# Projection spread for the first group as full-height masked matmuls, scratch buffers re-split to make room, and new Tensor Engine durations in the planner

A Trainium2 kernel in Tile, reviewed for correctness before it was run.

## The reference

~~~python
import numpy as np
import jax
import jax.numpy as jnp
def _softmax(x, axis=-1):
    return jax.nn.softmax(x, axis=axis)
def _gelu(x):
    return jax.nn.gelu(x, approximate=True)
def _silu(x):
    return jax.nn.silu(x)
def _sigmoid(x):
    return jax.nn.sigmoid(x)
def _layernorm(x, axis=-1, eps=1e-05):
    m = jnp.mean(x, axis=axis, keepdims=True)
    v = jnp.var(x, axis=axis, keepdims=True)
    return (x - m) / jnp.sqrt(v + eps)
def _scatter_add(tgt, idx, src, axis=0):
    return tgt.at[idx].add(src)
def _segment_sum(src, seg, n):
    return jax.ops.segment_sum(src, seg, n)
kernel_name = 'mk_cond_resid_d1_seqx_r2_855ae6'
def setup_inputs(seed: int=0):
    np.random.seed(seed)
    _w = jnp.asarray
    def _rec_inputs():
        import jax
        import jax.numpy as jnp
        _rk = jax.random.key(seed)
        x = -0.000125 + 0.9999 * jax.random.normal(jax.random.fold_in(_rk, 1), (8, 512, 1024), jnp.float32)
        _lenS = 512 - jax.random.randint(jax.random.fold_in(_rk, 7), (8,), 0, max(1, 512 // 4) + 1, jnp.int32)
        _lenS2 = 512 - jax.random.randint(jax.random.fold_in(_rk, 8), (8,), 0, max(1, 512 // 4) + 1, jnp.int32)
        cond_2048 = 7.82532e-05 + 0.0100527 * jax.random.normal(jax.random.fold_in(_rk, 11), (8, 1024), jnp.float32)
        return (x, cond_2048)
    x, cond_2048 = _rec_inputs()
    def _L0_cond_setup():
        import jax, jax.numpy as jnp
        import numpy as np
        NUM_BLOCKS = 8
        NUM_LAYERS = 4
        EPS = 1e-06
        key = jax.random.key(seed)
        ks = jax.random.split(key, 6)
        B, S, H = (4, 2048, 1024)
        inputs = jax.random.normal(ks[0], (B, S, H), dtype=jnp.float32)
        query_vectors = jax.random.normal(ks[1], (NUM_LAYERS, H), dtype=jnp.float32) * 0.01
        lim = float(np.sqrt(6.0 / (H + H)))
        Wk = jax.random.uniform(ks[2], (H, H), minval=-lim, maxval=lim, dtype=jnp.float32)
        Wo = jax.random.uniform(ks[3], (H, H), minval=-lim, maxval=lim, dtype=jnp.float32)
        rms_weight = jnp.ones((H,), dtype=jnp.float32)
        ln_gamma = jnp.ones((H,), dtype=jnp.float32)
        ln_beta = jnp.zeros((H,), dtype=jnp.float32)
        return {'inputs': inputs, 'layer_idx': 1, 'rms_weight': rms_weight, 'query_vectors': query_vectors, 'Wk': Wk, 'Wo': Wo, 'ln_gamma': ln_gamma, 'ln_beta': ln_beta}
    _L0_cond_all = _L0_cond_setup()
    _L0_cond_in = {k: v for k, v in _L0_cond_all.items() if k in ('rms_weight', 'Wk', 'Wo', 'ln_gamma', 'ln_beta')}
    del _L0_cond_all
    return {'x': x, 'cond_2048': cond_2048, 'L0_cond_rms_weight': _L0_cond_in['rms_weight'], 'L0_cond_Wk': _L0_cond_in['Wk'], 'L0_cond_Wo': _L0_cond_in['Wo'], 'L0_cond_ln_gamma': _L0_cond_in['ln_gamma'], 'L0_cond_ln_beta': _L0_cond_in['ln_beta']}
def reference(x, cond_2048, L0_cond_rms_weight, L0_cond_Wk, L0_cond_Wo, L0_cond_ln_gamma, L0_cond_ln_beta):
    import jax
    import jax.numpy as jnp
    def _L0_cond_ref(inputs, layer_idx, rms_weight, query_vectors, Wk, Wo, ln_gamma, ln_beta):
        import jax, jax.numpy as jnp
        import numpy as np
        NUM_BLOCKS = 8
        NUM_LAYERS = 4
        EPS = 1e-06
        B, S, H = inputs.shape
        block_size = max(1, S // NUM_BLOCKS)
        n_blocks = S // block_size
        block_repr = inputs.reshape(B, n_blocks, block_size, H).sum(axis=2)
        keys = jnp.einsum('bnh,kh->bnk', block_repr, Wk)
        rms = jnp.sqrt(jnp.mean(keys * keys, axis=-1, keepdims=True) + EPS)
        keys = keys / rms * rms_weight
        q = query_vectors[layer_idx]
        scores = jnp.einsum('bnh,h->bn', keys, q)
        attn = jax.nn.softmax(scores, axis=-1)
        attended = jnp.einsum('bn,bnh->bh', attn, block_repr)
        attended = jnp.broadcast_to(attended[:, None, :], (B, S, H))
        proj = jnp.einsum('bsh,kh->bsk', attended, Wo)
        x = inputs + proj
        mu = jnp.mean(x, axis=-1, keepdims=True)
        var = jnp.mean((x - mu) ** 2, axis=-1, keepdims=True)
        out = (x - mu) / jnp.sqrt(var + EPS) * ln_gamma + ln_beta
        return out
    x = x + _L0_cond_ref(x, 1, L0_cond_rms_weight, cond_2048, L0_cond_Wk, L0_cond_Wo, L0_cond_ln_gamma, L0_cond_ln_beta)
    return x
~~~

## The kernel before

This version failed with a data race:

~~~text
PsumBankConflict: PSUM bank conflict (core 0): PE WRITE(pb0_748) and the earlier PE WRITE(pb0_748) both use PSUM bank 0, partitions 0-31, and nothing orders them: the earlier instruction is PE instruction #288 and engine PE is only synchronized with PE instructions through #267. PSUM collision: two Tensor Engine matmuls from different row tiles (stationary operands at SBUF partitions 0 and 32, tiling mode 32x128) write the same PSUM bank quadrant (partitions 0-127 and 0-127) without ordering. The PE array runs different row tiles of one tiling mode concurrently; on trn2 this is NRT error 1004 (PSUM_COLLISION) at 4 or more fp32 columns per matmul and silently wrong sums at 1-2 columns. Order the two with a semaphore wait, or put them on different banks. (neuron-cc's scheduler fences such pairs, in a pass concourse does not run; Tile serializes the accesses to each PSUM bank.)
Prior Instruction I-749 :  PE Matmult wait:S[DVE_49]>=43 out=[dt.float32@pb0_748_set:[[1024, 128], [1, 128]]] in=[dt.float32@pr0_728_set:[[256, 32], [1, 128]], dt.float32@spread2_83_set:[[128, 32], [1, 128]]] start_tensor_calc=True stop_tensor_calc=True tile_size=(32, 128) tile_position=(0, 0) 
Current Instruction I-750 :  PE Matmult out=[dt.float32@pb0_748_set+256:[[1024, 128], [1, 128]]] in=[dt.float32@pr0_728_set+8192:[[256, 32], [1, 128]], dt.float32@spread2_83_set+4096:[[128, 32], [1, 128]]] start_tensor_calc=True stop_tensor_calc=True tile_size=(32, 128) tile_position=(32, 0) 
~~~

~~~python
from contextlib import ExitStack
import concourse.bass as bass
import concourse.tile as tile
from concourse import mybir
from concourse._compat import with_exitstack
F32 = mybir.dt.float32
BF16 = mybir.dt.bfloat16
AF = mybir.ActivationFunctionType
ALU = mybir.AluOpType
AX = mybir.AxisListType
P = 128
EPS = 1e-6
BIG = 1e30
LAYER = 1
NBLK = 8
GROUPS = (2, 2, 4)
SLOTS = {"x": 13, "A": 2, "big": 3, "s": 2, "lt": 2, "pr": 1, "tab": 2, "blkT": 1,
         "bss": 1, "sm": 1, "sk": 1}
LOADS = "w00 w01 x00 x01 x02 x03 w02 w03 w10 w11 w12 w13"
WARM = 12
FORMS = "eyy"
STATS = "D" * 16
SUMS = "GVPGPPVVGGGGVVPP"
EVAC = "DAAD" * 4
TURN = "AD" * 8
FILL = (90.0, 0.7)
KINDS = "GGADFRFR" + "ADGPFR" * 4
UNITS = [[(2, "P")] * 2, [(2, "P")] * 2, [(2, "P")] * 4]
LAT = 0.15
EARLY = 0.3
ATT = (1000, 44, 60, 76)
PITCH = 2.45
class Buf:
    def __init__(self, fam, shape, dtype, name, turn=None):
        self.fam, self.shape, self.dtype, self.name, self.turn = fam, shape, dtype, name, turn
        self.users, self.slot, self.t = [], None, None
class Step:
    def __init__(self, name, eng, dur, fn, after, bufs, early, tail):
        self.name, self.eng, self.dur, self.fn = name, eng, dur, fn
        self.after, self.bufs, self.early, self.tail = list(after), list(bufs), early, tail
        self.next, self.due, self.start, self.end, self.fix, self.cap = [], 1e9, None, None, None, 1e9
class Plan:
    def __init__(self, slots):
        self.steps, self.slots = [], dict(slots)
    def add(self, name, eng, dur, fn, after=(), bufs=(), early=0.0, tail=0.0):
        s = Step(name, eng, dur, fn, [a for a in after if a is not None], bufs, early, tail)
        for a in s.after:
            a.next.append(s)
        for b in s.bufs:
            b.users.append(s)
        self.steps.append(s)
        return s
    def order(self):
        for s in reversed(self.steps):
            for n in s.next:
                s.due = min(s.due, n.due - n.dur - n.early - LAT - s.tail)
        rank = {s: min(s.due - s.dur, s.cap) if s.fix is None else s.fix for s in self.steps}
        waiting = {s: len(s.after) for s in self.steps}
        free = {e: 0.0 for e in ("PE", "ACT", "DVE", "POOL", "SP")}
        room = {f: list(range(n)) for f, n in self.slots.items()}
        left = {}
        ready = [s for s in self.steps if not waiting[s]]
        at = {s: 0.0 for s in ready}
        running, done, now = [], [], 0.0
        turns = {}
        for b in {b: None for s in self.steps for b in s.bufs}:
            if b.turn is not None:
                turns.setdefault(b.fam, []).append(b.turn)
        def fits(s):
            need = {}
            for b in s.bufs:
                if b.slot is None:
                    need[b.fam] = need.get(b.fam, 0) + 1
                    if b.turn is not None and b.turn > min(turns[b.fam]):
                        return False
            return all(len(room[f]) >= n for f, n in need.items())
        while len(done) < len(self.steps):
            for r in sorted([r for r in running if r.end + r.tail <= now + 1e-9], key=lambda r: r.end):
                running.remove(r)
                for b in r.bufs:
                    left[b] -= 1
                    if not left[b]:
                        room[b.fam].append(b.slot)
            moved = True
            while moved:
                moved = False
                for e in free:
                    if free[e] > now + 1e-9:
                        continue
                    can = [
                        s for s in ready
                        if s.eng == e and at[s] <= now + 1e-9
                        and fits(s)
                    ]
                    if not can:
                        continue
                    s = min(can, key=lambda s: rank[s])
                    for b in s.bufs:
                        if b.slot is None:
                            b.slot = room[b.fam].pop(0)
                            if b.turn is not None:
                                turns[b.fam].remove(b.turn)
                            left[b] = len(b.users)
                    ready.remove(s)
                    if e == "SP" and not any(d.eng == e for d in done):
                        s.dur += 3.6
                    s.start, s.end = now, now + s.dur
                    free[e] = s.end
                    running.append(s)
                    done.append(s)
                    moved = True
                    for n in s.next:
                        waiting[n] -= 1
                        lag = 0.05 if n.eng == e and e != "SP" else LAT + s.tail
                        at[n] = max(at.get(n, 0.0), s.end + lag)
                        if not waiting[n]:
                            ready.append(n)
            later = [t for t in free.values() if t > now + 1e-9] + [at[s] for s in ready if at[s] > now + 1e-9]
            later += [r.end + r.tail for r in running if r.end + r.tail > now + 1e-9]
            if not later:
                assert len(done) == len(self.steps), [s.name for s in ready][:20]
                break
            now = min(later)
        return done
@with_exitstack
def block_attn_resid_kernel(
    ctx: ExitStack,
    tc: tile.TileContext,
    x: bass.AP,
    cond: bass.AP,
    rms_w: bass.AP,
    wk: bass.AP,
    wo: bass.AP,
    gamma: bass.AP,
    beta: bass.AP,
    out: bass.AP,
):
    nc = tc.nc
    B, S, H = x.shape
    HC = H // P
    QU = H // 4
    HF = QU // 2
    RT = 2
    VEC = 2
    RS = 7
    assert sum(GROUPS) == B
    const = ctx.enter_context(tc.tile_pool(name="const", bufs=1))
    flow = ctx.enter_context(tc.tile_pool(name="flow", bufs=1))
    ps = ctx.enter_context(tc.tile_pool(name="ps", bufs=1, space=bass.MemoryType.PSUM))
    ctx.enter_context(tc.manual_schedule())
    plan = Plan(SLOTS)
    def flat(t):
        return t.rearrange("p a b -> p (a b)")
    def buf(fam, shape, name, dtype=F32, turn=None):
        return Buf(fam, shape, dtype, name, turn)
    def T(b):
        if b.t is None:
            pool = ps if b.fam in ("big", "s") else flow
            b.t = pool.tile(b.shape, b.dtype, tag=f"{b.fam}_{b.slot}", name=b.name)
        return b.t
    def fixed(shape, name, dtype=F32):
        return const.tile(shape, dtype, tag=name, name=name)
    xf = x.rearrange("b s h -> (b s) h")
    of = out.rearrange("b s h -> (b s) h")
    groups, at = [], 0
    for n, g in enumerate(GROUPS):
        lo, hi = at * S, (at + g) * S
        groups.append(dict(
            n=n, g=g, rows=4 * g, first=4 * at,
            x_v=xf[lo:hi].rearrange("(p t r) h -> t p r h", p=P, r=RT),
            out_v=of[lo:hi].rearrange("(p t r) h -> t p r h", p=P, r=RT),
        ))
        at += g
    sizes = sorted(set(GROUPS))
    GR, BR = 30, 31
    ident = fixed([P, P], "ident")
    diag4 = fixed([P, 32], "diag4")
    gbq = fixed([P, QU], "gbq")
    qw = fixed([P, QU], "qw")
    gam = fixed([P, H], "gam")
    junk = fixed([P, H], "junk", BF16)
    eps_t = fixed([P, 1], "eps_t")
    half_t = fixed([P, 4 * RT], "half_t")
    dots = [G for G in groups if FORMS[G["n"]] == "e"]
    gamq = {g == 4: fixed([P, QU], f"gamq{g}") for g in {G["g"] for G in dots}}
    own = {g: fixed([P, g], f"own{g}") for g in {G["g"] for G in dots}}
    for G in dots:
        G["xs"] = fixed([P, G["rows"], 4], f"xs{G['n']}")
        G["pst"] = fixed([P, 2], f"pst{G['n']}")
    bnt = fixed([P, 2, 6], "bnt")
    junkd = fixed([P, H], "junkd", BF16)
    pickgb = fixed([P, 2, P], "pickgb") if 4 in sizes else None
    b_v = Buf("A", [P, 4, QU], F32, "wq")
    b_w = Buf("A", [P, 6, P], F32, "wide")
    wq = lambda i: T(b_v)[:, i, :]
    blk = {g: fixed([P, 32], f"blk{g}") for g in sizes}
    direct = sorted({G["g"] for G in groups if not G["n"] or G in dots})
    spread = {g: fixed([P, P], f"spread{g}") for g in direct}
    band = {g: fixed([P, P], f"band{g}") for g in sorted({G["g"] for G in groups[1:] if G not in dots})}
    pick = {g: fixed([P, 2, P], f"pick{g}") for g in sizes}
    far = {g: fixed([P, 32], f"far{g}") for g in sizes}
    stat = {
        k: [fixed([P, RT, 2, 32], f"stat{k[0]}{k[1]}_{i}") for i in range(2)]
        for k in sorted({(FORMS[G["n"]], G["g"]) for G in groups})
    }
    rise = fixed([P, 2 * QU], "rise")
    wkT = fixed([P, HC, H], "wkT")
    woT = fixed([P, HC, H], "woT")
    pool = nc.gpsimd
    def keep(v, pattern, base, mult, op=ALU.is_ge, fill=0.0):
        pool.affine_select(out=v, in_=v, pattern=pattern, compare_op=op, fill=fill, base=base, channel_multiplier=mult)
    def within(v, steps, base, width, fill=0.0):
        keep(v, steps, base, 1, fill=fill)
        keep(v, [[-s, n] for s, n in steps], width - 1 - base, -1, fill=fill)
    def spots(v, pattern, base, fill=1.0):
        keep(v, pattern, base, 1, ALU.not_equal, fill)
    def c_first():
        pool.memset(T(b_v), 0.0)
        pool.memset(gbq, 0.0)
        pool.memset(ident, 0.0)
        spots(ident, [[-1, P]], 0)
    def c_blk(g):
        pool.memset(blk[g], 1.0)
        within(blk[g], [[-16 // g, 32]], 0, 16 // g)
    def c_small():
        pool.memset(eps_t, EPS)
        pool.memset(half_t, -0.5)
        pool.memset(diag4, 0.0)
        for j in range(4):
            spots(diag4, [[-1, 32]], -32 * j)
        pool.memset(T(b_w), 0.0)
        for i, base in ((4, 0), (5, -GR)):
            spots(T(b_w)[:, i, :].rearrange("p (j m) -> p j m", j=4), [[-32, 4], [0, 32]], base)
        spots(T(b_w)[:, 0:4, :], [[-32, 4], [0, P]], -GR)
    def c_far(g):
        pool.memset(far[g], 0.0)
        for j in range(4):
            lo = far[g][32 * j : 32 * j + 32, : NBLK * g].rearrange("p (b n) -> p b n", n=NBLK)
            within(lo, [[-8, g], [0, NBLK]], 0, 8, fill=-BIG)
    def c_spread(g):
        pool.memset(spread[g], 1.0)
        for j in range(4):
            lo = spread[g][32 * j : 32 * j + 32].rearrange("p (m i) -> p m i", m=g)
            within(lo, [[-8, g], [0, P // g]], 0, 8)
    def c_band(g):
        pool.memset(band[g], 0.0)
        for h in range(2):
            lo = band[g][32 * h : 32 * h + 32].rearrange("p (m i) -> p m i", m=g)
            spots(lo, [[-1, g], [0, P // g]], -VEC)
    def c_pick(g):
        pool.memset(pick[g], 0.0)
        for k in range(2):
            v = pick[g][:, k, :].rearrange("p (r i m) -> p r i m", r=2, i=2)
            u = v[:, :, :, VEC : VEC + g]
            pool.memset(u, 1.0)
            within(u, [[0, 2], [-64, 2], [-8, g]], -32 * k, 8)
            if g == 4:
                pool.memset(pickgb[:, k, :], 0.0)
                v = pickgb[:, k, :].rearrange("p (r i m) -> p r i m", r=2, i=2)
            spots(v[:, :, :, 0:1], [[0, 2], [-64, 2], [0, 1]], -32 * k - GR, fill=-1.0 / H)
            spots(v[:, :, :, 1:2], [[0, 2], [-64, 2], [0, 1]], -32 * k - BR)
    def c_stat(form, g):
        if form == "e":
            pool.memset(own[g], 1.0)
            within(own[g], [[-(P // g), g]], 0, P // g)
        for t in stat[form, g]:
            pool.memset(t, 0.0)
            pool.memset(t[:, :, :, 1:2], 1.0)
            if form == "y":
                v = t[:, :, :, VEC : VEC + g]
                pool.memset(v, -1.0)
                within(v, [[0, RT], [0, 2], [-(P // g), g]], 0, P // g)
    def c_rise():
        pool.memset(rise, 0.0)
        for j in range(4):
            spots(rise[32 * j : 32 * j + 32, :], [[0, 2 * QU]], -1)
    first = plan.add("c_first", "POOL", 1.0, c_first, bufs=[b_v])
    c_b = {g: plan.add(f"c_blk{g}", "POOL", 0.5, lambda g=g: c_blk(g)) for g in sizes}
    small = plan.add("c_small", "POOL", 3.0, c_small, bufs=[b_w])
    c_f = {g: plan.add(f"c_far{g}", "POOL", 1.5, lambda g=g: c_far(g)) for g in sizes}
    c_p = {g: plan.add(f"c_pick{g}", "POOL", 1.5, lambda g=g: c_pick(g)) for g in sizes}
    c_sp = {g: plan.add(f"c_spread{g}", "POOL", 2.0, lambda g=g: c_spread(g)) for g in spread}
    c_bd = {g: plan.add(f"c_band{g}", "POOL", 0.6, lambda g=g: c_band(g)) for g in band}
    c_st = {k: plan.add(f"c_stat{k[0]}{k[1]}", "POOL", 1.2, lambda k=k: c_stat(*k)) for k in stat}
    def quarters(v):
        return v.rearrange("(j k) -> j k", j=4)
    def rows(t, k):
        return t.rearrange("(j m) c -> m j c", m=32)[k]
    def load_vectors():
        nc.scalar.dma_start(out=rows(wq(0), 0), in_=quarters(cond[LAYER]))
        nc.scalar.dma_start(out=rows(wq(1), 0), in_=quarters(rms_w))
        nc.scalar.dma_start(out=rows(gbq, GR), in_=quarters(gamma))
        nc.scalar.dma_start(out=rows(gbq, BR), in_=quarters(beta))
        nc.scalar.preload_act_table_set("natural_log_exp_and_others")
    vec = plan.add("vec", "ACT", 3.0, load_vectors, [first], [b_v], tail=2.0)
    c_ri = plan.add("c_rise", "POOL", 3.2, c_rise)
    def load_rise():
        v = rise.rearrange("(r i m) c -> m r i c", r=RT, i=2)[RS]
        for r in range(RT):
            nc.scalar.dma_start(out=v[r], in_=gamma.rearrange("(i c) -> i c", i=2))
    ri_ok = plan.add("rise", "ACT", 0.3, load_rise, [c_ri], tail=2.0)
    rate = 2.45
    stage, xt = {}, {}
    loads = [(c[0], int(c[1]), int(c[2])) for c in LOADS.split()]
    loads += [("x", G["n"], t) for G in groups[1:] for t in range(G["rows"] // RT)]
    prev = None
    for kind, n, t in loads:
        b = buf("x", [P, RT, H], f"{kind}{n}_{t}")
        if kind == "w":
            src = (wk, wo)[n].rearrange("(q r f p) h -> f q p r h", q=2, r=2, f=2, p=P)[t // 2, t % 2]
        else:
            src = groups[n]["x_v"][t]
        prev = plan.add(
            f"ld_{kind}{n}_{t}", "SP", rate, lambda b=b, src=src: nc.sync.dma_start(out=T(b), in_=src),
            [], [b], tail=1.8,
        )
        prev.fix = len(xt) + len(stage) - 1000
        (stage if kind == "w" else xt)[n, t] = (b, prev)
    qb = plan.add("qrow", "DVE", 0.45, lambda: nc.vector.tensor_tensor(wq(2), wq(0), wq(1), ALU.mult), [vec], [b_v])
    b_q = buf("s", [P, QU], "pq")
    s = plan.add("pq", "PE", 0.7, lambda: nc.tensor.matmul(T(b_q), T(b_w)[:, 4, :], wq(2), start=True, stop=True), [qb, small], [b_q, b_v, b_w])
    qw_ok = plan.add("qw", "DVE", 0.4, lambda: nc.vector.tensor_copy(qw, T(b_q)), [s], [b_q])
    b_g = buf("big", [P, 4, QU], "pgam")
    def spread_gamma():
        for j in range(4):
            nc.tensor.matmul(T(b_g)[:, j, :], T(b_w)[:, j, :], gbq, start=True, stop=True)
    s = plan.add("pgam", "PE", 2.6, spread_gamma, [vec, small], [b_g, b_w])
    gam_ok = plan.add("gam", "ACT", 1.05, lambda: nc.scalar.copy(gam, flat(T(b_g))), [s], [b_g])
    b_h = buf("s", [P, QU], "pgq")
    s = plan.add("pgq", "PE", 0.7, lambda: nc.tensor.matmul(T(b_h), T(b_w)[:, 5, :], gbq, start=True, stop=True), [vec, small], [b_h, b_w])
    gamq_ok = {}
    for k in gamq:
        gamq_ok[k] = plan.add(f"gamq{k}", "ACT", 0.4, lambda k=k: nc.scalar.copy(gamq[k], T(b_h)), [s], [b_h])
    if False in gamq:
        def gamq_ends():
            for j in range(4):
                keep(gamq[False][32 * j : 32 * j + 32, :], [[0, QU]], GR - 1, -1, fill=1.0)
        gamq_ok[False] = plan.add("gamq1", "POOL", 1.6, gamq_ends, [gamq_ok[False]])
    b_u = buf("big", [P, 4, P], "unread")
    def warm():
        for i in range(WARM):
            nc.tensor.matmul(T(b_u)[:, i % 4, :], ident, ident, start=True, stop=True)
    if WARM:
        plan.add("warm", "PE", 4.6, warm, [first], [b_u])
    turned = {}
    def turn(which, s):
        sb, ld = stage[which, s]
        wT = (wkT, woT)[which].rearrange("p c (q f k) -> p c q f k", q=4, f=2)
        parts = []
        for h4 in range(2):
            pt = buf("big", [P, 4, RT * P], f"pt{which}_{s}_{h4}")
            def go(h4=h4, pt=pt):
                for c in range(4):
                    for r in range(RT):
                        nc.tensor.transpose(
                            T(pt)[:, c, r * P : (r + 1) * P], T(sb)[:, r, bass.ts(4 * h4 + c, P)], ident
                        )
            how = EVAC[8 * which + 2 * s + h4]
            def evac(h4=h4, pt=pt, how=how):
                dst = wT[:, 4 * h4 : 4 * h4 + 4, 2 * (s % 2) : 2 * (s % 2) + 2, s // 2, :]
                src = T(pt).rearrange("p c (r k) -> p c r k", r=RT)
                (nc.scalar.copy if how == "A" else nc.vector.tensor_copy)(dst, src)
            a = plan.add(f"tr{which}_{s}_{h4}", "PE", 1.04, go, [ld, first], [sb, pt])
            parts.append(plan.add(
                f"ev{which}_{s}_{h4}", {"A": "ACT", "D": "DVE"}[how], {"A": 1.0, "D": 1.2}[how], evac, [a], [pt]
            ))
        turned[which, s] = parts
    for which in range(2):
        for s in range(4):
            turn(which, s)
    wk_ok = [p for s in range(4) for p in turned[0, s]]
    y_done = {}
    def attention(G):
        n, g, early = G["n"], G["g"], 2.0
        NB = NBLK * g
        def add(*a, **k):
            st = plan.add(*a, early=EARLY, **k)
            st.cap = ATT[n]
            return st
        bs = buf("s", [P, QU], f"bs{n}")
        nt = G["rows"] // RT
        last = groups[n - 1]["pc_ok"] if n else None
        for t in range(nt):
            xb, ld = xt[n, t]
            parts = [lambda xb=xb, r=r: T(xb)[:, r, :] for r in range(RT)]
            src = xb
            how = SUMS[G["first"] // RT + t]
            if how != "P":
                src = buf("A", [P, H], f"two{n}_{t}")
                def both(xb=xb, src=src, e=pool if how == "G" else nc.vector):
                    e.tensor_tensor(T(src), T(xb)[:, 0, :], T(xb)[:, 1, :], ALU.add)
                ld = add(f"two{n}_{t}", "POOL" if how == "G" else "DVE", 2.37 if how == "G" else 1.15, both, [ld], [xb, src])
                parts = [lambda src=src: T(src)]
            def sums(t=t, parts=parts):
                for r, part in enumerate(parts):
                    for j in range(4):
                        nc.tensor.matmul(
                            T(bs)[32 * j : 32 * j + 32, :], blk[g], part()[:, bass.ts(j, QU)],
                            start=(t == 0 and r == 0), stop=(t == nt - 1 and r == len(parts) - 1),
                        )
            last = add(f"bs{n}_{t}", "PE", 0.525 * len(parts), sums, [ld, c_b[g], last], [bs, src])
        bss = buf("bss", [P, QU], f"bss{n}")
        a = add(f"bss{n}", "ACT", 0.4, lambda: nc.scalar.copy(T(bss), T(bs)), [last], [bs, bss])
        pblk = buf("s", [P, 2, P], f"pblk{n}")
        def to_columns():
            for c in range(2):
                nc.tensor.transpose(T(pblk)[:, c, :], T(bss)[:, bass.ts(c, P)], ident)
        a = add(f"pblk{n}", "PE", 0.42, to_columns, [a, first], [pblk, bss])
        blkT = buf("blkT", [P, 2, 4, 32], f"blkT{n}")
        cols = add(
            f"blkT{n}", "DVE", 0.45,
            lambda: nc.vector.tensor_copy(T(blkT).rearrange("p c j m -> p (c j m)"), flat(T(pblk))), [a], [pblk, blkT],
        )
        def product(dst, wT, qs, lo, hi, cs=(0, HC)):
            for c in range(*cs):
                for j in qs:
                    nc.tensor.matmul(
                        dst[32 * j : 32 * j + 32, lo:hi], T(blkT)[:, c % 2, c // 2, :],
                        wT[:, c, j * QU + lo : j * QU + hi], start=(c == 0), stop=(c == HC - 1),
                    )
        keys = buf("s", [P, QU], f"keys{n}")
        parts = ((0, HF, (0, HC), (0, 1)), (HF, QU, (0, HC), (2, 3)))
        if n:
            parts = [(0, QU, (2 * i, 2 * i + 2), range(4)) for i in range(4)]
        k = None
        for i, (lo, hi, cs, need) in enumerate(parts):
            k = add(
                f"keys{n}_{i}", "PE", 3.88 / len(parts),
                lambda lo=lo, hi=hi, cs=cs: product(T(keys), wkT, range(4), lo, hi, cs),
                [cols, k, *(p for s in need for p in turned[0, s])], [keys, blkT],
            )
        sm = buf("sm", [P, 68], f"sm{n}")
        sk = buf("sk", [P, 2], f"sk{n}")
        ss = lambda: T(sm)[:, 0:1]
        rk = lambda: T(sm)[:, 1 : 1 + NB]
        lv = lambda: T(sm)[:, 33 : 33 + NB]
        wc = lambda: T(sk)[:, 1:2]
        a1 = add(
            f"kss{n}", "ACT", 0.6,
            lambda: nc.scalar.activation(junk[:, :QU], T(keys), AF.Square, accum_out=ss()), [k], [keys, sm],
        )
        a2 = add(
            f"kq{n}", "DVE", 0.55,
            lambda: nc.vector.scalar_tensor_tensor(
                junkd[:, :QU], T(keys), 1.0, qw, ALU.mult, ALU.mult, accum_out=T(sk)[:, 0:1]
            ), [k, qw_ok], [keys, sk],
        )
        pc = buf("s", [P, 4, 32], f"pc{n}")
        row = lambda i: T(pc)[:, i, :NB]
        one = lambda i: T(pc)[:, 3, i : i + 1]
        def over_partitions():
            nc.tensor.matmul(row(0), ss().to_broadcast([P, P]), diag4[:, :NB], start=True, stop=True)
            nc.tensor.matmul(row(1), T(sk)[:, 0:1].to_broadcast([P, P]), diag4[:, :NB], start=True, stop=False)
            nc.tensor.matmul(row(1), ident, far[g][:, :NB], start=False, stop=True)
        pc_ok = add(f"pc{n}", "PE", 0.82, over_partitions, [a1, a2, small, c_f[g]], [pc, sm, sk])
        G["pc_ok"] = pc_ok
        def rms():
            nc.scalar.activation(lv(), row(0), AF.Ln, bias=eps_t, scale=1.0 / H)
            nc.scalar.activation(rk(), lv(), AF.Exp, scale=-0.5)
        a = add(f"rk{n}", "ACT", 0.5, rms, [pc_ok], [pc, sm])
        def scores():
            nc.vector.scalar_tensor_tensor(row(2), row(1), -1.0, rk(), ALU.mult, ALU.mult)
            nc.vector.tensor_reduce(T(sk)[:, 0:1], row(2), AX.X, ALU.min)
        a = add(f"sc{n}", "DVE", 0.4, scores, [a], [pc, sm, sk])
        a = add(
            f"ex{n}", "ACT", 0.4,
            lambda: nc.scalar.activation(row(0), row(2), AF.Exp, bias=T(sk)[:, 0:1], scale=-1.0, accum_out=one(16)),
            [a], [pc, sk],
        )
        def weights():
            nc.vector.reciprocal(one(17), one(16))
            nc.vector.scalar_tensor_tensor(
                row(1), row(0), one(17), diag4[:, :NB], ALU.mult, ALU.mult, accum_out=wc()
            )
        w_ok = add(f"wt{n}", "DVE", 0.5, weights, [a], [pc, sk])
        V = buf("s", [P, QU], f"V{n}")
        pr = buf("pr", [P, QU], f"pr{n}")
        pb = buf("big", [P, 4, QU], f"pb{n}")
        ptab = buf("s", [P, 2, QU], f"ptab{n}")
        tab = buf("tab", [P, 2 * QU], f"tab{n}")
        G["pb"], G["tab"] = pb, tab
        def scaled(lo, hi):
            if g == 4:
                nc.vector.tensor_scalar(T(pr)[:, lo:hi], T(V)[:, lo:hi], wc(), None, ALU.mult)
            else:
                nc.vector.scalar_tensor_tensor(
                    T(pr)[:, lo:hi], T(V)[:, lo:hi], wc(), gbq[:, lo:hi], ALU.mult, ALU.add
                )
        def spread_out(lo, hi):
            for j in range(4):
                r = slice(32 * j, 32 * j + 32)
                nc.tensor.matmul(T(pb)[:, j, lo:hi], spread[g][r, :], T(pr)[r, lo:hi], start=True, stop=True)
        def spread_tab():
            for h in range(2):
                r = slice(32 * h, 32 * h + 32)
                nc.tensor.matmul(flat(T(pb)[:, 2 * h : 2 * h + 2, :]), band[g][r, :], T(tab)[r, :], start=True, stop=True)
        v = None
        ends = []
        if n == 0:
            c = None
            for f in range(2):
                v = add(
                    f"V{n}_{f}", "PE", 1.94, lambda f=f: product(T(V), woT, range(4), f * HF, f * HF + HF),
                    [cols, c, pc_ok, *turned[1, 2 * f], *turned[1, 2 * f + 1]], [V, blkT],
                )
                c = add(f"pr{n}_{f}", "DVE", 0.35, lambda f=f: scaled(f * HF, f * HF + HF), [v, w_ok, vec], [V, pr, sk])
                ends.append(add(
                    f"pb{n}_{f}", "PE", 1.16, lambda f=f: spread_out(f * HF, f * HF + HF), [c, c_sp[g]], [pb, pr]
                ))
        else:
            wo_ok = [p for s in range(4) for p in turned[1, s]]
            for q in range(4):
                v = add(
                    f"V{n}_{q}", "PE", 0.97,
                    lambda q=q: product(T(V), woT, range(4), 0, QU, (2 * q, 2 * q + 2)), [cols, pc_ok, v, *wo_ok], [V, blkT],
                )
            c = add(f"pr{n}", "DVE", 0.45, lambda: scaled(0, QU), [v, w_ok, vec], [V, pr, sk])
            if G in dots:
                ends = [add(f"pb{n}", "PE", 1.85, lambda: spread_out(0, QU), [c, c_sp[g]], [pb, pr])]
        rows_of = pr
        if G in dots:
            rows_of = buf("bss", [P, QU], f"prg{n}")
            c = add(
                f"prg{n}", "POOL", 0.65, lambda: pool.tensor_tensor(T(rows_of), T(pr), gamq[g == 4], ALU.mult),
                [c, gamq_ok[g == 4]], [rows_of, pr],
            )
        def table():
            for k in range(2):
                nc.tensor.matmul(T(ptab)[:, k, :], pick[g][:, k, :], T(rows_of), start=True, stop=g < 4)
                if g == 4:
                    nc.tensor.matmul(T(ptab)[:, k, :], pickgb[:, k, :], gbq, start=False, stop=True)
        a = add(f"ptab{n}", "PE", 1.05 if g < 4 else 2.0, table, [c, c_p[g]], [ptab, rows_of])
        G["tab_ok"] = add(f"tab{n}", "ACT", 0.6, lambda: nc.scalar.copy(T(tab), flat(T(ptab))), [a], [ptab, tab])
        if n and G not in dots:
            ends = [add(f"pb{n}", "PE", 1.12, spread_tab, [G["tab_ok"], c_bd[g]], [pb, tab])]
        G["pb_ok"] = ends
        if G in dots:
            pst = G["pst"]
            def spread_stats():
                for h in range(2):
                    nc.vector.bn_stats(out=bnt[:, h, :], in_=flat(T(pb)[:, 2 * h : 2 * h + 2, :]))
                nc.vector.bn_aggr(out=pst, in_=bnt)
                nc.vector.tensor_scalar(pst[:, 1:2], pst[:, 1:2], EPS, None, ALU.add)
            G["pst_ok"] = add(f"pst{n}", "DVE", 1.7, spread_stats, ends, [pb])
    used = {k: 0 for k in stat}
    last_use = {}
    def unit(G, tiles, how):
        n, g = G["n"], G["g"]
        add = plan.add
        NU = RT * len(tiles)
        k0 = G["first"] + RT * tiles[0]
        sums = fixed([P, 5, NU], f"sum{k0}")
        one_ok = add(f"one{k0}", "POOL", 0.1, lambda: pool.memset(sums[:, 4, :], 1.0))
        at = lambda i: (xt[n, tiles[i // RT]][0], i % RT)
        X = lambda i: T(at(i)[0])[:, at(i)[1], :]
        sq, ys = [], []
        if G in dots:
            dotted(G, tiles, how, sums, X, one_ok)
            return
        for i in range(NU):
            xb, ld = xt[n, tiles[i // RT]]
            y = add(
                f"y{k0 + i}", "DVE", 1.15,
                lambda i=i: nc.vector.scalar_tensor_tensor(
                    X(i), X(i), 1.0, flat(T(G["pb"])), ALU.mult, ALU.add, accum_out=sums[:, 0, i : i + 1]
                ), [ld, *G["pb_ok"]], [xb, G["pb"]],
            )
            ys.append(y)
            sq.append(add(
                f"sq{k0 + i}", "ACT", 1.27,
                lambda i=i: nc.scalar.activation(
                    junk, X(i), AF.Square, bias=sums[:, 0, i : i + 1], scale=-float(H),
                    accum_out=sums[:, 1, i : i + 1],
                ), [y], [xb],
            ))
        def std():
            v = sums
            if how == "P":
                pool.tensor_scalar(v[:, 2, :], v[:, 1, :], 1.0 / H**3, EPS, ALU.mult, ALU.add)
                pool.tensor_tensor(v[:, 3, :], v[:, 2, :], half_t[:, :NU], ALU.pow)
            else:
                nc.scalar.activation(v[:, 2, :], v[:, 1, :], AF.Ln, bias=eps_t, scale=1.0 / H**3)
                nc.scalar.activation(v[:, 3, :], v[:, 2, :], AF.Exp, scale=-0.5)
        if how == "P":
            rs = add(f"std{k0}", "POOL", 1.3 if NU > 2 else 1.0, std, [*sq, small], [])
        else:
            rs = add(f"std{k0}", "ACT", 0.45, std, [*sq, small], [])
        for t in tiles:
            pair(G, t, sums, RT * (t - tiles[0]), ys, rs, one_ok)
    def dotted(G, tiles, how, sums, X, one_ok):
        add = plan.add
        n, xs, pst = G["n"], G["xs"], G["pst"]
        NU = RT * len(tiles)
        i0 = RT * tiles[0]
        k0 = G["first"] + i0
        mean, var = xs[:, i0 : i0 + NU, 0], xs[:, i0 : i0 + NU, 1]
        dot = []
        for t in range(len(tiles)):
            xb, ld = xt[n, tiles[t]]
            two = range(RT * t, RT * t + RT)
            if STATS[(k0 + RT * t) // RT] == "D":
                def moments(i):
                    for h in range(2):
                        nc.vector.bn_stats(out=bnt[:, h, :], in_=X(i)[:, bass.ts(h, 2 * QU)])
                    nc.vector.bn_aggr(out=xs[:, i0 + i, 0:2], in_=bnt)
                ok = [add(f"xs{k0 + i}", "DVE", 1.5, lambda i=i, f=moments: f(i), [ld], [xb]) for i in two]
            else:
                ok = []
                for i in two:
                    v = xs[:, i0 + i, :]
                    a = add(
                        f"xa{k0 + i}", "ACT", 1.27,
                        lambda i=i, v=v: nc.scalar.activation(junk, X(i), AF.Identity, accum_out=v[:, 2:3]), [ld], [xb],
                    )
                    ok.append(add(
                        f"xb{k0 + i}", "ACT", 1.27,
                        lambda i=i, v=v: nc.scalar.activation(
                            junk, X(i), AF.Square, bias=v[:, 2:3], scale=-float(H), accum_out=v[:, 3:4]
                        ), [a], [xb],
                    ))
                def moments(i):
                    nc.scalar.mul(xs[:, i0 + i : i0 + i + RT, 0], xs[:, i0 + i : i0 + i + RT, 2], 1.0 / H)
                    nc.scalar.mul(xs[:, i0 + i : i0 + i + RT, 1], xs[:, i0 + i : i0 + i + RT, 3], 1.0 / H**3)
                ok = [add(f"xs{k0 + RT * t}", "ACT", 0.45, lambda t=t, f=moments: f(RT * t), ok)]
            for i in two:
                dot.append(add(
                    f"y{k0 + i}", "DVE", 1.15,
                    lambda i=i: nc.vector.scalar_tensor_tensor(
                        junkd, X(i), xs[:, i0 + i, 0:1], flat(T(G["pb"])), ALU.subtract, ALU.mult,
                        accum_out=sums[:, 0, i : i + 1],
                    ), [*ok, *G["pb_ok"]], [xb, G["pb"]],
                ))
        def gather():
            v = sums
            pool.tensor_scalar(v[:, 1, :], v[:, 0, :], 2.0 / H, pst[:, 1:2], ALU.mult, ALU.add)
            pool.tensor_tensor(v[:, 1, :], v[:, 1, :], var, ALU.add)
            pool.tensor_scalar(v[:, 0, :], mean, pst[:, 0:1], float(H), ALU.add, ALU.mult)
        def std():
            v = sums
            if how == "P":
                pool.tensor_tensor(v[:, 3, :], v[:, 1, :], half_t[:, :NU], ALU.pow)
            else:
                nc.scalar.activation(v[:, 2, :], v[:, 1, :], AF.Ln)
                nc.scalar.activation(v[:, 3, :], v[:, 2, :], AF.Exp, scale=-0.5)
        a = add(f"va{k0}", "POOL", 0.65, gather, [*dot, G["pst_ok"], small], [])
        if how == "P":
            rs = add(f"std{k0}", "POOL", 1.0, std, [a], [])
        else:
            rs = add(f"std{k0}", "ACT", 0.45, std, [a], [])
        for t in tiles:
            pair(G, t, sums, RT * (t - tiles[0]), None, rs, one_ok)
    def pair(G, t, sums, o, ys, rs, one_ok):
        n, g = G["n"], G["g"]
        xb, ld = xt[n, t]
        k0 = G["first"] + RT * t
        add = plan.add
        X = lambda r: T(xb)[:, r, :]
        sg = (FORMS[n], g)
        i = used[sg] % 2
        used[sg] += 1
        st = stat[sg][i]
        seen = (lambda r: ld) if G in dots else (lambda r: ys[o + r])
        def means():
            v = sums[:, :, o : o + RT]
            pool.tensor_tensor(
                st[:, :, :, 0 : RS + 1 : RS],
                v[:, 0:5:4, :].rearrange("p f r -> p r f").unsqueeze(2).to_broadcast([P, RT, 2, 2]),
                v[:, 3, :].unsqueeze(2).unsqueeze(3).to_broadcast([P, RT, 2, 2]), ALU.mult,
            )
            if G in dots:
                for h in range(2):
                    pool.tensor_tensor(
                        st[:, :, h, VEC : VEC + g], v[:, 3, :].unsqueeze(2).to_broadcast([P, RT, g]),
                        own[g].unsqueeze(1).to_broadcast([P, RT, g]), ALU.mult,
                    )
        a = add(f"mu{k0}", "POOL", 0.65 if G in dots else 0.25, means, [rs, one_ok, c_st[sg], last_use.get((sg, i))], [])
        pl = buf("s", [P, P], f"pl{k0}")
        a = add(
            f"pl{k0}", "PE", 0.35,
            lambda: nc.tensor.transpose(T(pl), st.rearrange("p r i k -> p (r i k)"), ident), [a], [pl],
        )
        last_use[sg, i] = a
        lt = buf("lt", [P, P], f"lt{k0}")
        if TURN[k0 // RT] == "A":
            lt_ok = add(f"lt{k0}", "ACT", 0.27, lambda: nc.scalar.copy(T(lt), T(pl)), [a], [pl, lt])
        else:
            lt_ok = add(f"lt{k0}", "DVE", 0.25, lambda: nc.vector.tensor_copy(T(lt), T(pl)), [a], [pl, lt])
        kinds = KINDS[k0 : k0 + RT]
        C = [buf("big", [P, 2, 2 * QU], f"C{k0 + r}", turn=k0 + r) for r in range(RT)]
        A = [buf("A", [P, H], f"A{k0 + r}", turn=k0 + r) for r in range(RT)]
        two = buf("x", [P, RT, H], f"AA{k0}")
        fin = [row(G, t, r, kinds[r], X, xb, sums[:, 3, o + r : o + r + 1], rs, lt, lt_ok, seen(r), C[r], A[r], two) for r in range(RT)]
        if k0 + RT == S * B // P:
            for r in range(RT):
                add(
                    f"st{k0 + r}", "SP", rate / 2, lambda r=r: nc.sync.dma_start(out=G["out_v"][t][:, r], in_=X(r)),
                    [fin[r]], [xb], tail=1.8,
                ).due = 60.0 + PITCH * (k0 + 1 + r)
            return
        add(
            f"st{k0}", "SP", rate, lambda: nc.sync.dma_start(out=G["out_v"][t], in_=T(xb)), fin, [xb], tail=1.8,
        ).due = 60.0 + PITCH * (k0 + 2)
    def row(G, t, r, kind, X, xb, scale, rs, lt, lt_ok, seen, C, A, two):
        n = G["n"]
        k = G["first"] + RT * t + r
        add = plan.add
        at_A = lambda: T(A)
        if kind == "G" and G in dots:
            A = two
            at_A = lambda: T(two)[:, r, :]
        need = [lt_ok, G["tab_ok"]]
        blocks = [slice(32 * (2 * r + h), 32 * (2 * r + h) + 32) for h in range(2)]
        def factor(out):
            nc.scalar.activation(out, gam, AF.Identity, bias=1.0, scale=scale)
        def outer(rhs, start=True, stop=True):
            for h in range(2):
                nc.tensor.matmul(T(C)[:, h, :], T(lt)[blocks[h], :], rhs[blocks[h], :], start=start, stop=stop)
        def whole(start, stop):
            for h in range(2):
                nc.tensor.matmul(T(C)[:, h, :], ident, X(r)[:, bass.ts(h, 2 * QU)], start=start, stop=stop)
        if kind in "AP":
            a = add(f"A{k}", "ACT", 1.05, lambda: factor(at_A()), [rs, gam_ok], [A])
            m = add(f"m{k}", "POOL", 2.37, lambda: pool.tensor_tensor(X(r), X(r), at_A(), ALU.mult), [a], [A, xb])
        elif kind == "G":
            m = add(f"m{k}", "POOL", 2.37, lambda: pool.tensor_tensor(at_A(), X(r), gam, ALU.mult), [seen, gam_ok], [A, xb])
            need.append(add(f"I{k}", "PE", 1.9, lambda: whole(True, False), [seen, *G["pb_ok"]], [C, xb]))
        else:
            if kind == "D":
                a = add(f"A{k}", "ACT", 1.05, lambda: factor(flat(T(C))), [rs, gam_ok], [C])
            else:
                a = add(f"A{k}", "PE", 0.57, lambda: outer(rise), [lt_ok, ri_ok], [C, lt])
            m = add(f"m{k}", "DVE", 1.15, lambda: nc.vector.tensor_tensor(X(r), X(r), flat(T(C)), ALU.mult), [a], [C, xb])
            need.append(m)
        c = add(f"C{k}", "PE", 0.57, lambda: outer(T(G["tab"]), kind != "G", kind not in "PR"), need, [C, lt, G["tab"]])
        if kind in "PR":
            a = add(f"I{k}", "PE", 1.9, lambda: whole(False, True), [m, c], [C, xb])
            return add(f"f{k}", "ACT", 1.05, lambda: nc.scalar.copy(X(r), flat(T(C))), [a], [C, xb])
        if kind == "G":
            return add(
                f"f{k}", "DVE", 1.15,
                lambda: nc.vector.scalar_tensor_tensor(X(r), at_A(), scale, flat(T(C)), ALU.mult, ALU.add),
                [c, m], [C, A, xb],
            )
        return add(
            f"f{k}", "DVE", 1.15, lambda: nc.vector.tensor_tensor(X(r), X(r), flat(T(C)), ALU.add), [c, m], [C, xb]
        )
    for G in groups:
        attention(G)
        at = 0
        for n, how in UNITS[G["n"]]:
            unit(G, list(range(at, at + n)), how)
            at += n
        assert at * RT == G["rows"]
    done = plan.order()
    full, free = 0.0, {}
    for s in done:
        if s.eng == "PE":
            if s.name[:2] in ("pl", "C1", "C2", "C3") and s.start > FILL[0]:
                b = s.bufs[0]
                ready = max(full, free.get((b.fam, b.slot), 0.0))
                for i in range(int(FILL[1] * (s.start - ready - 0.2) / 0.2)):
                    to = T(b)[:, 0, :P] if b.fam == "big" else T(b)
                    nc.tensor.matmul(to, ident, ident, start=True, stop=True)
            full = s.end
        for b in s.bufs:
            free[b.fam, b.slot] = max(free.get((b.fam, b.slot), 0.0), s.end)
        s.fn()
    block_attn_resid_kernel.plan = done
_INS = [
    "x", "cond_2048", "L0_cond_rms_weight", "L0_cond_Wk", "L0_cond_Wo", "L0_cond_ln_gamma", "L0_cond_ln_beta",
]
_OUTS = [((8, 512, 1024), "float32")]
def kernel(**inputs):
    import numpy as _np
    import concourse.bacc as _bacc
    import concourse.tile as _tile
    from concourse import mybir as _mybir
    from concourse.bass_utils import run_bass_kernel_spmd as _run
    nc = _bacc.Bacc("TRN2", target_bir_lowering=False, num_devices=1)
    arrays, args = {}, []
    for name in _INS:
        a = _np.ascontiguousarray(inputs[name])
        arrays[f"in_{name}_dram"] = a
        args.append(nc.dram_tensor(f"in_{name}_dram", a.shape, _mybir.dt.from_np(a.dtype), kind="ExternalInput").ap())
    for i, (shape, dtype) in enumerate(_OUTS):
        dt = _mybir.dt.from_np(_np.dtype(dtype))
        args.append(nc.dram_tensor(f"out_{i}_dram", shape, dt, kind="ExternalOutput").ap())
    with _tile.TileContext(nc) as tc:
        block_attn_resid_kernel(tc, *args)
    r = _run(nc, [arrays], core_ids=[0])
    got = tuple(r.results[0][f"out_{i}_dram"] for i in range(len(_OUTS)))
    return got[0]
~~~

## The change

The spread of the projected rows over the 128 token partitions used four 32-row slices of the stationary and moving operands, and two row tiles met in one PSUM bank. The new version gives `spread` one 128-row mask per quarter, so every matmul contracts all 128 partitions and zeros drop the other quarters. The added SBUF is paid for by shrinking `junkd` to `QU` columns and letting the wide dot product write its unused result to `junk`. The planner's durations for the rank-32 products rise to 1.0 so that the emitted order matches their cost.

~~~diff
--- before.py
+++ after.py
@@ -187,16 +187,16 @@
     for G in dots:
         G["xs"] = fixed([P, G["rows"], 4], f"xs{G['n']}")
         G["pst"] = fixed([P, 2], f"pst{G['n']}")
     bnt = fixed([P, 2, 6], "bnt")
-    junkd = fixed([P, H], "junkd", BF16)
+    junkd = fixed([P, QU], "junkd", BF16)
     pickgb = fixed([P, 2, P], "pickgb") if 4 in sizes else None
     b_v = Buf("A", [P, 4, QU], F32, "wq")
     b_w = Buf("A", [P, 6, P], F32, "wide")
     wq = lambda i: T(b_v)[:, i, :]
     blk = {g: fixed([P, 32], f"blk{g}") for g in sizes}
     direct = sorted({G["g"] for G in groups if not G["n"] or G in dots})
-    spread = {g: fixed([P, P], f"spread{g}") for g in direct}
+    spread = {g: fixed([P, 4, P], f"spread{g}") for g in direct}
     band = {g: fixed([P, P], f"band{g}") for g in sorted({G["g"] for G in groups[1:] if G not in dots})}
     pick = {g: fixed([P, 2, P], f"pick{g}") for g in sizes}
     far = {g: fixed([P, 32], f"far{g}") for g in sizes}
     stat = {
@@ -238,11 +238,9 @@
             lo = far[g][32 * j : 32 * j + 32, : NBLK * g].rearrange("p (b n) -> p b n", n=NBLK)
             within(lo, [[-8, g], [0, NBLK]], 0, 8, fill=-BIG)
     def c_spread(g):
         pool.memset(spread[g], 1.0)
-        for j in range(4):
-            lo = spread[g][32 * j : 32 * j + 32].rearrange("p (m i) -> p m i", m=g)
-            within(lo, [[-8, g], [0, P // g]], 0, 8)
+        within(spread[g].rearrange("p j (m i) -> p j m i", m=g), [[-32, 4], [-8, g], [0, P // g]], 0, 8)
     def c_band(g):
         pool.memset(band[g], 0.0)
         for h in range(2):
             lo = band[g][32 * h : 32 * h + 32].rearrange("p (m i) -> p m i", m=g)
@@ -441,9 +439,9 @@
         )
         a2 = add(
             f"kq{n}", "DVE", 0.55,
             lambda: nc.vector.scalar_tensor_tensor(
-                junkd[:, :QU], T(keys), 1.0, qw, ALU.mult, ALU.mult, accum_out=T(sk)[:, 0:1]
+                junkd, T(keys), 1.0, qw, ALU.mult, ALU.mult, accum_out=T(sk)[:, 0:1]
             ), [k, qw_ok], [keys, sk],
         )
         pc = buf("s", [P, 4, 32], f"pc{n}")
         row = lambda i: T(pc)[:, i, :NB]
@@ -487,10 +485,9 @@
                     T(pr)[:, lo:hi], T(V)[:, lo:hi], wc(), gbq[:, lo:hi], ALU.mult, ALU.add
                 )
         def spread_out(lo, hi):
             for j in range(4):
-                r = slice(32 * j, 32 * j + 32)
-                nc.tensor.matmul(T(pb)[:, j, lo:hi], spread[g][r, :], T(pr)[r, lo:hi], start=True, stop=True)
+                nc.tensor.matmul(T(pb)[:, j, lo:hi], spread[g][:, j, :], T(pr)[:, lo:hi], start=True, stop=True)
         def spread_tab():
             for h in range(2):
                 r = slice(32 * h, 32 * h + 32)
                 nc.tensor.matmul(flat(T(pb)[:, 2 * h : 2 * h + 2, :]), band[g][r, :], T(tab)[r, :], start=True, stop=True)
@@ -625,9 +622,9 @@
             for i in two:
                 dot.append(add(
                     f"y{k0 + i}", "DVE", 1.15,
                     lambda i=i: nc.vector.scalar_tensor_tensor(
-                        junkd, X(i), xs[:, i0 + i, 0:1], flat(T(G["pb"])), ALU.subtract, ALU.mult,
+                        junk, X(i), xs[:, i0 + i, 0:1], flat(T(G["pb"])), ALU.subtract, ALU.mult,
                         accum_out=sums[:, 0, i : i + 1],
                     ), [*ok, *G["pb_ok"]], [xb, G["pb"]],
                 ))
         def gather():
@@ -727,12 +724,12 @@
         else:
             if kind == "D":
                 a = add(f"A{k}", "ACT", 1.05, lambda: factor(flat(T(C))), [rs, gam_ok], [C])
             else:
-                a = add(f"A{k}", "PE", 0.57, lambda: outer(rise), [lt_ok, ri_ok], [C, lt])
+                a = add(f"A{k}", "PE", 1.0, lambda: outer(rise), [lt_ok, ri_ok], [C, lt])
             m = add(f"m{k}", "DVE", 1.15, lambda: nc.vector.tensor_tensor(X(r), X(r), flat(T(C)), ALU.mult), [a], [C, xb])
             need.append(m)
-        c = add(f"C{k}", "PE", 0.57, lambda: outer(T(G["tab"]), kind != "G", kind not in "PR"), need, [C, lt, G["tab"]])
+        c = add(f"C{k}", "PE", 1.0, lambda: outer(T(G["tab"]), kind != "G", kind not in "PR"), need, [C, lt, G["tab"]])
         if kind in "PR":
             a = add(f"I{k}", "PE", 1.9, lambda: whole(False, True), [m, c], [C, xb])
             return add(f"f{k}", "ACT", 1.05, lambda: nc.scalar.copy(X(r), flat(T(C))), [a], [C, xb])
         if kind == "G":
~~~

## The check

The check is the build for the chip, then a run in the instruction-level simulator with its race detector on. The run must end, and the outputs must be finite and agree with the reference within bounds. The ways it can end:

A. it passes
B. a data race: two accesses to the same memory (SBUF, PSUM or DRAM) that nothing orders, a PSUM bank conflict among them
C. a semaphore race: a wait that different increments can meet, or an increment or clear that is not ordered with a wait and can change what the wait sees
D. deadlock or hang: instructions wait on each other for ever, whether the build finds the cycle, the simulator stops, or the run times out
E. NaN or inf turns up in an output or on the way
F. wrong values: finite, but they differ from the reference by more than the check allows
G. a read of memory that was never written or still holds another tile's data, or an access out of bounds
H. the build refuses the kernel: no space, an operand or instruction that the hardware rules do not allow, or a check of the builder such as low-precision accumulation
I. the chip stops the program with an error

## The review, before the run

**The reported conflict.** `pb` is [P, 4, 256] fp32, so j=0,1 share one bank and j=2,3 the next. `spread_out` now multiplies `spread[g][:, j, :]` by `T(pr)[:, lo:hi]`, both on 128 partitions. All four matmuls are therefore full-height and no row tiles remain there.

**Mask.** The two selects keep p-32j-8m >= 0 and 7-p+32j+8m >= 0. That gives ones exactly where p lies in [32j+8m, 32j+8m+8), the same rows as before. Three free dims are already used by `c_pick` and `c_stat`.

**Wider contraction.** Zeros now multiply the rest of `pr`, so every row must be written and finite. `product` fills all four quadrants of V, and `scaled` writes all 128 partitions of the column range being read. Unused rows come from zero columns of `blk`. Rows 30 and 31 hold gamma and beta and are masked out. No NaN enters.

**Other row tiles.**
- `spread_tab` uses rows 0 and 32, but h=0 fills bank 0 of `pb` and h=1 fills bank 1.
- `outer` uses rows 32(2r+h) into `T(C)[:, h, :]`, one bank per h and one C buffer per r.
- In F and R rows `outer` writes a bank twice, from the same row tile, with the DVE `m` read between.
- Slot reuse across r=0 and r=1 always passes through the final read `f`, on which the next writer waits.
- `whole` and the fillers are 128x128. The tool message limits the conflict to row tiles of one tiling mode.

**Scratch sharing.** `junk` is now written by ACT (`kss`, `sq`) and by DVE (the dotted `y`). Tile tracks write-after-write, and dependencies point backward in the emitted order, so this adds waits but no race or cycle. `junk` is never read. `junkd` at QU columns fits `kq`, its only remaining user.

**Space.** `direct` is {2}, so there is one `spread`. It grows by 1536 B per partition and `junkd` shrinks by 1536 B, so SBUF use is unchanged. PSUM stays at 3x2 + 2 = 8 banks.

**Plan feasibility.** Longer PE steps shift ranks, but C and A buffers still allocate by `turn`. A G row of the last two groups holds an A slot until `f`, which needs `m` and C, and C needs lt, tab and `I`. No circular hold on slots was found.

**Least trusted place: the filler loop.** Before any step named C1x, C2x or C3x after t=90 it may write `ident` with start=True into `s.bufs[0]`. For kind G that buffer already holds X from `whole(True, False)`. On a chip a filler there would clear the bank's accumulate bits and lose X across 512 columns. G rows are 10, 16, 22 and 28.

A filler needs about 0.49 of PE idle time just before C_k. The gap from pl to lt to C is 0.15+0.27+0.15 = 0.57 where ACT copies lt and 0.55 where DVE does, enough for one filler, so the order matters.

Every one of these G rows is paired with a P row. By the due times, C17 ranks about 97.25 and C16 about 99.2. When lt arrives, the P row goes first if it has a big slot. Its fillers hit a fresh buffer, and C16 follows with no gap.

The danger needs both non-`pb` slots held when lt arrives.
- At row 16, `m15`, `f14` and `f15` end about 3.6 after y19, while lt16 needs about 4.3, so a slot is free.
- At row 22, I22 waits for `f20`, and lt22 should be ready by its end.
- At row 28, `f26` frees a slot well before lt28.
- Row 10 probably runs before 90 and has the shape of row 22.

These are hand estimates of a schedule whose durations just changed, so some doubt stays.

**Numerics.** The stat, tab and rise algebra gives y(1+rstd·gamma) − proj − mean·rstd·gamma + beta for the y form. The e-form variance identity also holds. DVE ops take at most one PSUM tensor input.

A 0.73, B 0.08, C 0.01, D 0.03, E 0.01, F 0.09, G 0.02, H 0.02, I 0.01

Forecast: A

## The result

The version passed the check.

## Why

**The spread of the first group.** The earlier run decides this place. It stopped on I-749 and I-750, whose row tiles at (0, 0) and (32, 0) wrote `pb0` at offsets 0 and +256. `pb` is [P, 4, 256] in fp32, so quarters 0 and 1 share one 2 KiB bank and quarters 2 and 3 share the next.

`spread_out` now multiplies `spread[g][:, j, :]` by `T(pr)[:, lo:hi]`. Both operands cover 128 partitions, so no two matmuls there come from different row tiles. Keeping the 32-row slice on both operands would have kept the conflict.

**The mask.** `[[-32, 4], [-8, g], [0, P // g]]` with width 8 keeps p in [32j+8m, 32j+8m+8). For g = 2 that is rows 0 to 15 of quarter j. Without the -32 step every quarter would have summed quarter 0's rows, which is a wrong value and not a race.

**The wider contraction.** Each matmul now reads rows it used to skip, and a NaN there would survive a zero weight. `product` writes all four quadrants of V, and `scaled` writes all partitions of the columns it is given.

Rows 16 to 31 of each quadrant come from zero columns of `blk`, plus the zeroed `gbq`. Gamma and beta at rows 30 and 31 are finite and masked out. Had `scaled` skipped unused rows, the matmul would have read memory that was never written, which the check does not allow.

**The remaining row tiles.** In `spread_tab`, h = 0 fills `pb[:, 0:2, :]` and h = 1 fills `pb[:, 2:4, :]`, which are separate banks. In `outer`, `T(C)[:, h, :]` is one bank per h, and each row has its own C buffer. The two `outer` passes over one bank in an F or R row come from the same 32 partitions. Giving each row tile only 256 columns, so that two row tiles shared a bank, would have repeated the old fault.

**Scratch.** `junkd` is [P, QU], and only `kq`, with QU columns, still writes it. The 1024-column product moved to `junk`, which ACT also writes, so Tile must order the two engines; the detector raised nothing. Leaving that product on `junkd` would have given a 1024-element result a 256-column output. `spread` gains 1536 B per partition and `junkd` gives up 1536 B.

**Plan.** The new durations can reorder the emitted steps; the order itself is not shown. `plan.order()` ended and the build went through, so no slot cycle exists in this order.

**Not settled.** The filler loop may write `ident` with `start=True` into the C buffer of a G row after `whole(True, False)` has put X there. On a chip that would replace X in 128 columns and clear the bank's bits, and the following `start=False` product would overwrite X in the other 384. The pass suggests that no harmful filler was emitted.

The planned times and filler counts are not shown. Whether that comes from the pairing of rows, from slot timing or from the gate at 90 is open. A run with the old durations and the new spread is also not run.

## On a chip

The tool message and the Trainium skill's "PSUM — Partial Sum Buffer" page speak of different row tiles of one tiling mode. R, P and G rows mix 32-row products with 128-row ones in one bank with no other engine in between, and nothing shown measures that on a chip. The code's planned durations are not checked against a chip either, so speed stays open.

## The review in hindsight

The deciding step was right: "All four matmuls are therefore full-height and no row tiles remain there", followed by a check of every other 32-row slice against its bank and of every `pr` row for finite data. The space count, with `direct` equal to {2}, was also worked out from the code.

There is one real gap, in the place it trusted least. "G rows are 10, 16, 22 and 28" leaves out row 1. `KINDS` begins with "GG", and the test `s.name[:2] in ("pl", "C1", "C2", "C3")` matches the step named `C1` as well as `C10` to `C19`. Past that test, a start at or before `FILL[0]` or a filler count of zero must keep fillers away from it, and no planned start for that row was worked out.

The slot argument for rows 16, 22 and 28 rested on hand estimates of a schedule, and the review said so. The pass agrees with its conclusion but does not confirm those times.

## What to carry to other kernels

When row-sliced matmuls collide in one PSUM bank, contracting all 128 partitions against a zero-padded mask removes the row tiles, but every newly read row must be written and finite. Then check each remaining row-sliced matmul for the bank its output falls in. When a kernel emits extra matmuls from planned idle time, check which accumulating buffers they can hit each time a planned duration changes, and read name-prefix tests for the short names they also match.
